# A change to a kernel

A Trainium2 kernel in raw Bass. Each change is traced through the code before it is run; then its result is given, and at the end why.

## The inputs

From the reference program:

~~~python
kernel_name = 'mk_adj_ffn_d1_adj_r2_523c96'
~~~

The reference program's inputs, by name, type and shape:

~~~text
x: float32 [4096, 512]
adj: float32 [4096, 4096]
L0_gnn_key: float32 [4096, 512]
L0_gnn_value: float32 [4096, 512]
L0_gnn_Wq: float32 [512, 512]
L0_gnn_bq: float32 [512]
L0_gnn_Wk: float32 [512, 512]
L0_gnn_bk: float32 [512]
L0_gnn_Wv: float32 [512, 512]
L0_gnn_bv: float32 [512]
L0_gnn_Wm: float32 [512, 512]
L0_gnn_bm: float32 [512]
L0_ffn_Wg: float32 [512, 8]
L0_ffn_bg: float32 [8]
L0_ffn_We: float32 [8, 512, 512]
L0_ffn_be: float32 [8, 512]
~~~

## The kernel

This version passes the check below. Parts that the changes do not touch are left out, as marked.

~~~python
from contextlib import ExitStack
import concourse.bass as bass
from concourse import mybir
F32 = mybir.dt.float32
F16 = mybir.dt.float16
U32 = mybir.dt.uint32
ALU = mybir.AluOpType
ACT = mybir.ActivationFunctionType
AX_X = mybir.AxisListType.X
P = 128
NEG = -1e9
THRESHOLD = 1e-5
EPS = 1e-5
WS = 16.0
def graph_attention_moe_kernel(nc, x, adj, keyT, valueT, Wq, bq, Wk, bk, Wv, bv, WmT, bm, Wg, bg, WeT, be, outs):
    N, D = x.shape
    E = WeT.shape[0]
    KC = D // P
    T = N // P
    GT = D // P
# ... lines 21 to 23 left out
    C = N // CW
    MT = CW // P
    HALVES = len(outs)
    TH = T // HALVES
    NH = N // HALVES
    REGION = TH + 1
    DUMMY = E * REGION
# ... lines 31 to 35 left out
    TOKS = 16
    ROW = D + 2
    RING = 16
    YB = 4
    BEHIND = 3
# ... lines 41 to 43 left out
    TABLE_STEPS = 25
    assert TOKS % RING == 0 and len(OF_HALF) == SEQ and LEAD + PAIRS == BLOCKS and (T % HALVES) == 0
    PIECES = 4
    WP = D // 2
    assert E * 2 == TH and E == C and CW == D
# ... lines 49 to 55 stand in the diff
            return ctx.enter_context(nc.sbuf_tensor(name, shape, dt))
        def sem(name):
            return ctx.enter_context(nc.semaphore(name))
        key_region = sb("key_region", [P, 2 * KC * N], F16)
        val_region = sb("val_region", [P, 2 * T * D], F16)
        work = sb("work", [P, WORK], F32)
# ... lines 62 to 65 left out
        raw = val_region[:, 0:8 * KC * D].bitcast(F32).rearrange("p (w k d) -> p w k d", w=4, k=KC)
        wq_raw, wk_raw, wv_raw, wmT_raw = (raw[:, i] for i in range(4))
        w_split = val_region[:, 8 * KC * D:16 * KC * D].rearrange("p (w h k d) -> p w h k d", w=4, h=2, k=KC)
        wq, wk, wv, wmT = (w_split[:, i] for i in range(4))
        taken = [0]
        def carve(words):
            at = taken[0]
            taken[0] += words
            assert taken[0] <= WORK, taken
            return work[:, at:at + words]
        foldA = carve(KC * D).bitcast(F16).rearrange("p (h k d) -> p h k d", h=2, k=KC)
        foldV = carve(KC * D).bitcast(F16).rearrange("p (h k d) -> p h k d", h=2, k=KC)
        key_in = carve(KC * GW).rearrange("p (k n) -> p k n", k=KC)
        val_in = carve(KC * GW).rearrange("p (k n) -> p k n", k=KC)
        x_in = carve(GT * D).rearrange("p (t d) -> p t d", t=GT)
        vT = carve(KC * GW).bitcast(F16).rearrange("p (h k n) -> p h k n", h=2, k=KC)
        xnT = carve(KC * GW).bitcast(F16).rearrange("p (h k n) -> p h k n", h=2, k=KC)
        r_junk = carve(D)
        q_out = carve(KC * GW).bitcast(F16).rearrange("p (t h k n) -> p t h k n", t=GT, h=2, k=KC)
        g_row = carve(D)
# ... lines 86 to 89 left out
        taken[0] = 0
        w = carve(N)
        p_split = carve(N).bitcast(F16).rearrange("p (c h n) -> p c (h n)", c=C, h=2)
        adj_in = carve(ADJ * CW).rearrange("p (c n) -> p c n", c=ADJ)
        pT = carve(PTR * MT * P).bitcast(F16).rearrange("p (b f n) -> p b f n", b=PTR, f=2 * MT)
        s_adj = carve(2 * CW).rearrange("p (b n) -> p b n", b=2)
        prob = carve(2 * CW).rearrange("p (b n) -> p b n", b=2)
        q_in = carve(KC * P).bitcast(F16).rearrange("p (h k n) -> p h k n", h=2, k=KC)
        row_split = carve(D).bitcast(F16)
        row_hi_part, row_lo_part = row_split[:, 0:D], row_split[:, D:2 * D]
        ynT = carve(KC * P).bitcast(F16).rearrange("p (f n) -> p f n", f=2 * KC)
# ... lines 101 to 109 stand in the diff
        k_real = q1_words[0:1, BLOCKS * E:BLOCKS * E + BLOCKS]
        is_spare = q1_words[0:1, BLOCKS * E + BLOCKS:BLOCKS * E + 2 * BLOCKS]
        later = q1_words[:, 0:P]
        passed = q1_words[:, P:P + 2 * E].rearrange("p (i e) -> p i e", i=2)
        assert BLOCKS * (E + 2) <= KC * P
        taken[0] = 0
        be_all = carve(E * D).rearrange("p (e d) -> p e d", e=E)
        tokT = carve(YB * KC * P).bitcast(F16).rearrange("p (b h k n) -> p b h k n", b=YB, h=2, k=KC)
        y_tmp = carve(2 * D).rearrange("p (b d) -> p b d", b=2)
        assert taken[0] <= 12288
        moe_words = val_region[:, :].bitcast(F32)
        y_out = moe_words[:, 0:RING * D].rearrange("p (b d) -> p b d", b=RING)
        tok_in = [work[:, at:at + ROW] for at in range(12288, 12288 + YB * ROW, ROW)]
        tok_in += [moe_words[:, at:at + ROW] for at in range(RING * D, RING * D + (TOKS - YB) * ROW, ROW)]
        row_last = moe_words[:, RING * D + (TOKS - YB) * ROW:RING * D + (TOKS - YB + 1) * ROW]
        assert len(tok_in) == TOKS and 12288 + YB * ROW <= 14848
        ident = sb("ident", [P, P], F32)
        ones = sb("ones", [P, P], F32)
        neg_half = sb("neg_half", [P, GT], F32)
        c_row = sb("c_row", [P, D], F32)
# ... lines 130 to 142 left out
        moments = sb("moments", [P, GT, 2], F32)
        var_eps = sb("var_eps", [P, GT], F32)
        rstd = sb("rstd", [P, GT], F32)
# ... lines 146 to 165 left out
        tri = sb("tri", [P, P], F32)
        tri_half = sb("tri_half", [P, P], F16)
        ones_half = sb("ones_half", [P, P], F16)
        row_ids = sb("row_ids", [P, TH], F32)
# ... lines 170 to 176 stand in the diff
        slots_u = sb("slots_u", [P, 2], U32)
        gate_last = sb("gate_last", [P, 2], F32)
        slots_last = sb("slots_last", [P, 2], U32)
        blocks_u = sb("blocks_u", [P, E], U32)
# ... lines 181 to 209 left out
        slots = [nc.dram_tensor(f"slots{h}", ((DUMMY + 1) * P, ROW), F32, kind="Internal").ap() for h in range(HALVES)]
# ... lines 211 to 270 left out
        exp_done = sem("exp_done")
        p_hi = sem("p_hi")
# ... lines 273 to 285 left out
        we_loaded = [sem(f"we_loaded{e}") for e in range(E)]
# ... lines 287 to 293 left out
        row_hi = sem("row_hi")
# ... lines 295 to 300 left out
        gate_step = sem("gate_step")
        egap_done = sem("egap_done")
        pick_step = sem("pick_step")
        rank_mm = sem("rank_mm")
        slot_step = sem("slot_step")
        gate_put = sem("gate_put")
        slotted = sem("slotted")
        tables_step = sem("tables_step")
        slots_reset = sem("slots_reset")
        tables_done = sem("tables_done")
        overlaps_done = sem("overlaps_done")
        padded = [sem(f"padded{h}") for h in range(HALVES)]
        tok_loaded = [sem(f"tok_loaded{b}") for b in range(TOKS)]
        tok_meta = sem("tok_meta")
        tokT_mm = sem("tokT_mm")
        tokT_hi = sem("tokT_hi")
        tokT_lo = sem("tokT_lo")
        y_mm = sem("y_mm")
# ... lines 319 to 324 stand in the diff
            def __init__(self, first):
                self.first, self.h = first, OF_HALF[first]
                self.at = OF_HALF[:first].count(self.h) + self.h * BLOCKS
                self.b2, self.bank, self.b8, self.b16 = first % 2, first % YB, first % RING, first % TOKS
            def count(self, back=0):
                return self.first - back + 1
            def uses(self, n, back=0):
                return (self.first - back) // n + 1
            def added(self, back):
                return self.uses(RING, back) * 16 + PRIMED
            def has(self, back):
                return self.first >= back
            def beside(self, back):
                return self.has(back) and OF_HALF[self.first - back] == self.h
# ... lines 339 to 344 left out
        def _(sp):
# ... lines 346 to 349 left out
            with nc.allow_non_contiguous_dma(reason="small bias columns"):
# ... lines 351 to 353 left out
                sp.dma_start(bg_all[:, :], bg.rearrange("(a e) -> a e", a=1).to_broadcast([P, E])).then_inc(b_loaded, 16)
            sp.dma_start(bm_row, bm.rearrange("(a d) -> a d", a=1)).then_inc(b_loaded, 16)
            def load_group(g):
                sp.dma_start(val_in, valueT_v[:, :, bass.ds(g * GW, GW)]).then_inc(val_loaded, 16)
                sp.dma_start(x_in, x_groups[:, bass.ds(g * GT, GT), :]).then_inc(x_loaded, 16)
                sp.dma_start(key_in, keyT_v[:, :, bass.ds(g * GW, GW)]).then_inc(key_loaded, 16)
            load_group(0)
            with sp.Fori(0, G - 1) as g:
                sp.wait_ge(val_lo, g + 1)
                sp.dma_start(val_in, valueT_v[:, :, bass.ds(g * GW + GW, GW)]).then_inc(val_loaded, 16)
                sp.wait_ge(xnT_mm, g * GT + GT)
                sp.wait_ge(r_done, g * GT + GT)
                sp.dma_start(x_in, x_groups[:, bass.ds(g * GT + GT, GT), :]).then_inc(x_loaded, 16)
                sp.wait_ge(key_lo, g + 1)
                sp.dma_start(key_in, keyT_v[:, :, bass.ds(g * GW + GW, GW)]).then_inc(key_loaded, 16)
                sp.wait_ge(proj_lo, g * 8 + 8)
                sp.dma_start(q_dram[bass.ds(g * GT, GT)].rearrange("t p f -> p t f"),
# ... lines 371 to 385 left out
            def residual_io(t, h):
# ... lines 387 to 389 left out
                sp.dma_start(out_tiles[h][t - h * TH], x1_out).then_inc(x1_stored, 16)
# ... lines 391 to 394 left out
            def turn_probs(t, c):
                sp.wait_ge(p_lo, t * C + c + 1)
                settle()
                if not (is0(t) and c < PTR):
# ... lines 399 to 405 left out
            def attend_io(t, h=None, last=False):
                turn_probs(t - 1, 0)
                turn_probs(t - 1, 1)
                adjacency(t, 4)
                adjacency(t, 5)
                turn_probs(t - 1, 2)
                adjacency(t, 6)
                turn_probs(t - 1, 3)
                if h is not None:
                    residual_io(t - 2, h)
                adjacency(t, 7)
                for c in range(ADJ, C):
                    turn_probs(t - 1, c)
                    if not last and c < C - 1:
                        adjacency(t + 1, c - ADJ)
                    if c == 4 and h is not None:
                        turn_rows(t - 2)
                if not last:
                    sp.wait_ge(s_mm, t * C + C)
                    settle()
                    sp.dma_start(q_in, q_dram[t + 1]).then_inc(q_loaded, 16)
                    adjacency(t + 1, C - 1 - ADJ)
            def pad_regions(h):
                sp.wait_ge(tables_done, h + 1)
                for e in range(E):
                    at = sp.value_load(pad_at[0:1, h, e:e + 1], min_val=0, max_val=(DUMMY - 1) * P)
                    sp.dma_start(slots[h][bass.ds(at, P), :], pad_row[:, :]).then_inc(padded[h], 16)
            for c in range(ADJ, C):
                adjacency(0, c)
            for c in range(ADJ):
                adjacency(1, c)
            attend_io(1)
# ... lines 438 to 453 stand in the diff
                    sp.wait_ge(tokT_mm, st.count(TOKS))
                    sp.wait_ge(tok_meta, st.count(TOKS))
                at = sp.value_load(tab_row[0:1, bass.ds(st.at, 1)], min_val=0, max_val=DUMMY * P)
                sp.dma_start(tok_in[st.b16], slots[st.h][bass.ds(at, P), :]).then_inc(tok_loaded[st.b16], 16)
            def expert_ready(e):
                sp.wait_ge(we_loaded[e], 48)
                sp.sem_inc(we_ready, 1)
            sp.wait_ge(padded[0], 16 * E)
            for b in range(RING):
                sp.wait_ge(y_added[b], PRIMED)
            sp.wait_ge(slotted, 32 * TH)
# ... lines 465 to 467 left out
            sp.wait_ge(tables_done, 1)
# ... lines 469 to 475 left out
            sp.dma_start(out_tiles[1][TH - 1], x1_out).then_inc(x1_stored, 16)
# ... lines 477 to 494 left out
                load_block(st)
            expert_ready(6)
            load_block(lead[23])
            expert_ready(7)
            for st in lead[24:]:
                load_block(st)
            pad_regions(1)
            sp.wait_ge(slotted, 32 * T)
            sp.wait_ge(padded[1], 16 * E)
            for st in rest:
                load_block(st)
            for b in range(RING):
                sp.wait_ge(y_added[b], 16 * len(range(b, SEQ, RING)) + PRIMED)
        @block.gpsimd
        def _(pool):
# ... lines 510 to 518 left out
            nc.gpsimd.memset(tri[:, :], 1.0).then_inc(ident_step, 1)
            nc.gpsimd.memset(pad_row[:, :], 0.0).then_inc(ident_step, 1)
            pool.wait_ge(ident_step, 4)
            nc.gpsimd.affine_select(out=tri[:, :], in_=tri[:, :], compare_op=ALU.is_gt, fill=0.0, base=0,
                                    pattern=[[1, P]], channel_multiplier=-1).then_inc(pads_ready, 1)
            for dst, step, n, base, per_row in ((pad_row[:, D:D + 1], 0, 1, NH, 1), (block_no[:, :], -2, 2, 0, 1), (row_ids[:, :], P, TH, 0, 1),
# ... lines 525 to 528 left out
            for h in range(HALVES):
                for q in range(4):
                    rows = P // 4
                    part = slice(q * rows, (q + 1) * rows)
                    nc.gpsimd.dma_start(outs[h][NH + q * rows:NH + (q + 1) * rows, :], pad_row[part, 0:D]
                                        ).then_inc(y_added[8 * h + 2 * q], 16)
                    nc.gpsimd.dma_start(slots[h][DUMMY * P + q * rows:DUMMY * P + (q + 1) * rows, :], pad_row[part, :]
                                        ).then_inc(y_added[8 * h + 2 * q + 1], 16)
            with pool.Fori(0, G) as g:
                pool.wait_ge(var_done, g + 1)
                nc.gpsimd.tensor_tensor(rstd[:, :], var_eps[:, :], neg_half[:, :], ALU.pow).then_inc(rstd_done, 1)
            def settle():
                pool.sem_inc(wait_passed_pool, 1)
            def inverse_deviation(t):
                pool.wait_ge(yvar_done, t + 1)
                settle()
                nc.gpsimd.tensor_tensor(rstd[:, 0:1], var_eps[:, 0:1], neg_half[:, 0:1], ALU.pow).then_inc(yrstd_done, 1)
            def scatter_row(t, h, i):
                if i:
                    pool.wait_ge(slotted, t * 32 + 16)
# ... lines 549 to 555 stand in the diff
                settle()
                nc.gpsimd.indirect_dma_start(
                    out=slots[h], out_offset=bass.IndirectOffsetOnAxis(ap=where[:, i:i + 1], axis=0),
                    in_=row, in_offset=None).then_inc(slotted, 16)
            def scatter_rows(t, h):
                scatter_row(t, h, 0)
                scatter_row(t, h, 1)
            with pool.Fori(0, TH) as t:
                inverse_deviation(t)
                scatter_rows(t, 0)
            with pool.Fori(TH, T - 2) as t:
                inverse_deviation(t)
                scatter_rows(t, 1)
            inverse_deviation(T - 2)
            inverse_deviation(T - 1)
            def add_block(st):
                pool.wait_ge(y_scaled, st.count())
                settle()
# ... lines 574 to 581 stand in the diff
                        pool.wait_ge(y_added[(st.first - back) % RING], overlap + (st.added(back) - 16))
                        settle()
                nc.gpsimd.indirect_dma_start(
                    out=outs[st.h], out_offset=bass.IndirectOffsetOnAxis(ap=tok_id(st.b16), axis=0),
                    in_=y_out[:, st.b8, :], in_offset=None, compute_op=ALU.add).then_inc(y_added[st.b8], 16)
            for b in range(RING):
                pool.wait_ge(y_added[b], PRIMED)
                settle()
            pool.wait_ge(x1_stored, 16 * TH)
# ... lines 591 to 602 left out
        def _(act):
            def split_weights(pairs, loaded):
                for o in range(KC):
                    act.wait_ge(loaded[o], 32)
                    for dst, src in pairs:
                        nc.scalar.activation(dst[:, 0, o, :], src[:, o, :], ACT.Copy, scale=WS).then_inc(w_hi, 1)
            split_weights(((wq, wq_raw), (wk, wk_raw)), wqk_loaded)
            split_weights(((wv, wv_raw), (wmT, wmT_raw)), wvm_loaded)
            for i in range(2 * KC):
                act.wait_ge(fold_mm, i + 1)
                dst = (foldA if i < KC else foldV)[:, 0, i % KC, :]
                nc.scalar.activation(dst, ps[:, i, :], ACT.Copy, scale=1.0 / WS).then_inc(fold_hi, 1)
            def split_values(g):
                act.wait_ge(val_loaded, g * 16 + 16)
                if not is0(g):
                    act.wait_ge(proj_mm, g * 8 - 4)
                nc.scalar.activation(vT[:, 0], val_in, ACT.Copy).then_inc(val_hi, 1)
            def project(g, last=False):
                def turned(s):
                    act.wait_ge(xnT_mm, g * GT + s + 1)
                    if s == 0 and not is0(g):
                        act.wait_ge(proj_mm, g * 8)
                    nc.scalar.activation(xnT[:, 0, :, s * P:(s + 1) * P],
                                         tr_bank(s).rearrange("p (k n) -> p k n", k=KC), ACT.Copy).then_inc(xnT_hi, 1)
                for s in range(GT):
                    act.wait_ge(proj_mm, g * 8 + s + 1)
                    nc.scalar.activation(v[:, 0, g * GT + s, :], mm_bank(s), ACT.Copy).then_inc(proj_hi, 1)
# ... lines 630 to 633 left out
                for j in range(KC):
                    if j == (0 if last else 1):
                        act.wait_ge(key_loaded, g * 16 + 16)
                        nc.scalar.activation(kT[:, g, 0], key_in, ACT.Copy).then_inc(key_hi, 1)
                    act.wait_ge(proj_mm, g * 8 + 4 + j + 1)
                    if j == 0 and not is0(g):
# ... lines 640 to 645 left out
            with act.Fori(1, G - 1) as g:
                project(g)
            project(G - 1, last=True)
            def absolute(t, c):
                act.wait_ge(s_read, t * C + c + 1)
                if not is0(t):
                    act.wait_ge(p_hi, t * C - C + c + 1)
                nc.scalar.activation(w[:, c * CW:(c + 1) * CW], s_adj[:, c % 2, :], ACT.Abs).then_inc(abs_done, 1)
            def exponent(t, c):
                if c == 0:
                    act.wait_ge(bias_done, t + 1)
                if not (is0(t) and c < 2):
                    act.wait_ge(p_lo, t * C + c - 1)
                nc.scalar.activation(prob[:, c % 2, :], w[:, c * CW:(c + 1) * CW], ACT.Exp,
                                     bias=exp_bias[:, :], scale=1.0 / SS,
                                     accum_out=sum_part[:, c:c + 1]).then_inc(exp_done, 1)
                if not is0(t):
                    act.wait_ge(pT_loaded[c % PTR], (t - 1) * 16 * (C // PTR) + 16 * (c // PTR + 1))
                nc.scalar.activation(p_split[:, c, 0:CW], w[:, c * CW:(c + 1) * CW], ACT.Exp,
                                     bias=exp_bias[:, :], scale=1.0 / SS).then_inc(p_hi, 1)
# ... lines 666 to 677 left out
            def piece_high(i, q):
                act.wait_ge(piece_loaded, i * (PIECES * 16) + (q + 1) * 16)
                if not (is0(i) and q == 0):
                    act.wait_ge(piece_stored, i * (PIECES * 16) + q * 16)
                nc.scalar.activation(we_halves[:, 0, :], we_stage, ACT.Copy, scale=WS).then_inc(piece_hi, 1)
            def load_expert(e):
# ... lines 684 to 691 stand in the diff
                    exponent(t - 1, c)
                if stores:
                    store_piece(t - 3, 3)
                if splits:
                    load_piece(t - 2, 0)
                absolute(t, 0)
                if last:
                    load_expert(0)
                exponent(t - 1, 4)
                absolute(t, 1)
                if last:
                    load_expert(1)
                for c in range(5, C):
                    exponent(t - 1, c)
                absolute(t, 2)
                if splits:
                    piece_high(t - 2, 0)
                absolute(t, 3)
                if last:
                    load_expert(2)
                if splits:
                    store_piece(t - 2, 0)
                    load_piece(t - 2, 1)
                if routes:
                    split_rows(t - 2)
                absolute(t, 4)
                if splits:
                    piece_high(t - 2, 1)
                absolute(t, 5)
                if splits:
                    store_piece(t - 2, 1)
                    load_piece(t - 2, 2)
                absolute(t, 6)
                if splits:
                    piece_high(t - 2, 2)
                    store_piece(t - 2, 2)
                    load_piece(t - 2, 3)
                if routes and not last:
                    gap_exponent(t - 2)
                absolute(t, 7)
                if splits:
                    piece_high(t - 2, 3)
            def split_rows(t):
# ... lines 735 to 741 stand in the diff
            attend(1, False)
            attend(2, True, True)
            with act.Fori(3, TH + 2) as t:
                attend(t, True, True, True)
            attend(TH + 2, True, stores=True)
            with act.Fori(TH + 3, T - 1) as t:
                attend(t, True)
            act.wait_ge(piece_stored, 16 * PIECES * 2 * E)
            attend(T - 1, True)
            for c in range(C):
                exponent(T - 1, c)
# ... lines 753 to 760 stand in the diff
                if st.has(YB):
                    act.wait_ge(y_mm, st.count(YB))
                nc.scalar.activation(tokT[:, st.bank, 0], tokT_bank(st.b2).rearrange("p (k n) -> p k n", k=KC),
                                     ACT.Copy).then_inc(tokT_hi, 1)
            def block_gate(st):
                act.wait_ge(y_biased, st.count())
                if st.has(RING):
                    act.wait_ge(y_added[st.b8], st.added(RING))
                nc.scalar.activation(y_out[:, st.b8, :], y_tmp[:, st.b2, :], ACT.Copy,
# ... lines 770 to 774 left out
            for st in lead:
                block_hi(st.ahead())
                block_gate(st)
                if st.first == 0:
# ... lines 779 to 786 stand in the diff
                    gap_exponent(T - 1)
            for st in rest:
                if st.first + AHEAD < SEQ:
                    block_hi(st.ahead())
                block_gate(st)
        @block.vector
        def _(dve):
            def settle():
                dve.sem_inc(wait_passed, 1)
            nc.vector.memset(ones[:, :], 1.0).then_inc(ones_ready, 1)
# ... lines 797 to 811 left out
            for wide, col in ((bk_wide, bk_col), (bv_wide, bv_col)):
                for k in range(KC):
                    nc.vector.tensor_scalar(wide[:, 0, k, :], ones[:, :], col[:, k:k + 1], None, ALU.mult)
            nc.vector.tensor_copy(bq_split[:, :, 0], bq_col[:, :]).then_inc(b_hi, 1)
            dve.wait_ge(b_hi, 1)
            for wide, col in ((bk_wide, bk_col), (bv_wide, bv_col)):
                for k in range(KC):
                    nc.vector.scalar_tensor_tensor(wide[:, 1, k, :], ones[:, :], col[:, k:k + 1], wide[:, 0, k, :],
# ... lines 820 to 846 left out
            def spread(g):
# ... lines 848 to 853 left out
                for s in range(GT):
                    last = nc.vector.bn_aggr(moments[:, s, :], stats[:, s, :])
                last.then_inc(moments_done, 1)
                dve.wait_ge(moments_done, g + 1)
                nc.vector.tensor_scalar(var_eps[:, :], moments[:, :, 1], EPS, None, ALU.add).then_inc(var_done, 1)
            def normalize(g):
                dve.wait_ge(rstd_done, g + 1)
                for s in range(GT):
                    nc.vector.tensor_scalar(x_in[:, s, :], x_in[:, s, :], moments[:, s, 0:1], rstd[:, s:s + 1],
                                            ALU.subtract, ALU.mult).then_inc(xn_done, 1)
            def project(g, last=False):
# ... lines 865 to 869 left out
                def key_bias(s):
                    dve.wait_ge(xn_done, g * GT + s + 1)
                    if not (is0(g) and s == 0):
# ... lines 873 to 886 left out
                nc.vector.tensor_copy(r_all[:, bass.ds(g * GT, GT)], r_tmp[:, :]).then_inc(r_kept, 1)
# ... lines 888 to 907 left out
            with dve.Fori(1, G - 1) as g:
# ... lines 909 to 911 left out
            def row_consts(t):
                nc.vector.tensor_copy(r_cur[:, :], r_all[:, bass.ds(t, 1)]).then_inc(rcur_done, 1)
# ... lines 914 to 933 left out
            def low_half(t, c):
                dve.wait_ge(p_hi, t * C + c + 1)
                nc.vector.tensor_tensor(p_split[:, c, CW:2 * CW], prob[:, c % 2, :], p_split[:, c, 0:CW],
                                        ALU.subtract).then_inc(p_lo, 1)
            def inverse_sum(t):
                dve.wait_ge(exp_done, t * C + C)
# ... lines 940 to 946 left out
            def residual(t):
# ... lines 948 to 950 left out
                if not is0(t):
                    dve.wait_ge(x1_stored, t * 16)
                nc.vector.scalar_tensor_tensor(x1_out, o_last if isl(t, T) else o_bank, inv_sum[:, :], x_res, ALU.mult,
# ... lines 954 to 960 left out
            def route_stats(t):
                dve.wait_ge(x1_done, t + 1)
                nc.vector.bn_stats(stats[:, 0, :], x1_out).then_inc(ystats_done, 1)
                dve.wait_ge(ystats_done, t + 1)
                settle()
                nc.vector.bn_aggr(moments[:, 0, :], stats[:, 0, :]).then_inc(ymom_done, 1)
                dve.wait_ge(ymom_done, t + 1)
# ... lines 968 to 982 stand in the diff
                def step(ins):
                    n[0] += 1
                    ins.then_inc(done, 1)
                    dve.wait_ge(done, t * per_tile + n[0])
# ... lines 987 to 998 left out
                step(nc.vector.max_index(top_idx[:, :], top8[:, :], logits[:, :]))
                step(nc.vector.tensor_copy(top_idx_f[:, :], top_idx[:, :]))
                step(nc.vector.tensor_tensor(gap[:, :], top8[:, 1:2], top8[:, 0:1], ALU.subtract))
            def route_gates(t):
                gates = gate_last if isl(t, T) else gate
                step = stepper(gate_step, t, GATE_STEPS, 6)
                dve.wait_ge(egap_done, t + 1)
                step(nc.vector.tensor_scalar(den[:, :], egap[:, :], 1.0, None, ALU.add))
                step(nc.vector.reciprocal(gates[:, 0:1], den[:, :]))
                step(nc.vector.tensor_tensor(gates[:, 1:2], gates[:, 0:1], egap[:, :], ALU.mult))
                step = stepper(pick_step, t, PICK_STEPS)
                nc.vector.tensor_scalar(pick[:, 0, :], iota_e[:, :], top_idx_f[:, 0:1], None, ALU.is_equal)
                step(nc.vector.tensor_scalar(pick[:, 1, :], iota_e[:, :], top_idx_f[:, 1:2], None, ALU.is_equal))
                step(nc.vector.tensor_tensor(picked[:, :], pick[:, 0, :], pick[:, 1, :], ALU.add))
            def route_slots(t, h):
                step = stepper(slot_step, t, SLOT_STEPS)
                dve.wait_ge(rank_mm, t + 1)
                step(nc.vector.tensor_tensor(slot_of[:, :], rank_bank, next_slot[:, :], ALU.add))
                for i in range(2):
                    step(nc.vector.tensor_tensor_reduce(out=slot_junk[:, :], in0=pick[:, i, :], in1=slot_of[:, :],
# ... lines 1019 to 1025 stand in the diff
            row0 = slice(0, 1)
            def count_blocks(h):
                step = stepper(tables_step, h, TABLE_STEPS)
                nc.vector.tensor_copy(pad_at[row0, h, :], next_slot[row0, :])
                step(nc.vector.scalar_tensor_tensor(blocks_u[:, :], next_slot[:, :], float(P - 1),
# ... lines 1031 to 1035 left out
                step(nc.vector.tensor_copy(blocks_f[0][:, Z:], blocks_u[:, :]))
                nc.vector.tensor_scalar(region_gap[:, :], blocks_f[0][:, Z:], -1.0, float(REGION), ALU.mult, ALU.add)
            def sum_blocks(h):
                step = stepper(tables_step, h, TABLE_STEPS, 4)
                for i, back in enumerate((1, 2, 4)):
                    src, dst = blocks_f[i % 2], blocks_f[(i + 1) % 2]
                    step(nc.vector.tensor_tensor(dst[:, Z:], src[:, Z:], src[:, Z - back:Z - back + E], ALU.add))
                if h:
                    step(nc.vector.tensor_scalar(nd[:, :], blocks_f[1][:, Z + E - 1:Z + E], -1.0, float(BLOCKS), ALU.mult, ALU.add))
                    nc.vector.tensor_scalar(k_real[:, :], iota_k[:, :], nd[row0, :], None, ALU.subtract)
                    nc.vector.tensor_scalar(spans[:, 2:4], block_no[:, :], nd[:, :], None, ALU.subtract)
                    step(nc.vector.tensor_scalar(blocks_f[0][:, Z:], blocks_f[1][:, Z:], nd[:, :], None, ALU.add))
                else:
                    nc.vector.tensor_copy(spans[:, 2:4], block_no[:, :])
            def spread_blocks(h):
                step = stepper(tables_step, h, TABLE_STEPS, 9 if h else 7)
                ends, k_of = (blocks_f[0], k_real) if h else (blocks_f[1], iota_k)
                per_step = lambda row: row.rearrange("p (a e) -> p a e", a=1).to_broadcast([1, BLOCKS, E])
                step(nc.vector.tensor_tensor(behind[:, :, :],
                                             iota_k[:, :].rearrange("p (b a) -> p b a", a=1).to_broadcast([1, BLOCKS, E]),
                                             per_step(ends[row0, Z:]), ALU.is_ge))
                step(nc.vector.reduce_sum(tab_f[:, 1, :], behind[:, :, :], AX_X))
                step(nc.vector.tensor_tensor(behind[:, :, :], behind[:, :, :], per_step(region_gap[row0, :]), ALU.mult))
                step(nc.vector.reduce_sum(tab_f[:, 0, :], behind[:, :, :], AX_X))
                step(nc.vector.tensor_tensor(tab_f[:, 0, :], tab_f[:, 0, :], k_of[:, :], ALU.add))
            def mark_blocks(h):
                step = stepper(tables_step, h, TABLE_STEPS, 14 if h else 12)
                if h:
                    step(nc.vector.tensor_scalar(is_spare[:, :], tab_f[:, 0, :], 0.0, None, ALU.is_lt))
                    step(nc.vector.scalar_tensor_tensor(tab_f[:, 0, :], is_spare[:, :], float(DUMMY + BLOCKS), tab_f[:, 0, :],
                                                        ALU.mult, ALU.add))
                step(nc.vector.tensor_scalar(tab_f[:, 0, :], tab_f[:, 0, :], float(DUMMY), None, ALU.min))
                of_half = slice(h * BLOCKS, (h + 1) * BLOCKS)
                nc.vector.tensor_scalar(tab_row[:, of_half], tab_f[:, 0, :], float(P), None, ALU.mult)
                nc.vector.tensor_scalar(tab_expert[:, of_half], tab_f[:, 1, :], float(E - 1), None, ALU.min
                                        ).then_inc(tables_done, 1)
            def span_blocks(h):
                step = stepper(tables_step, h, TABLE_STEPS, 17 if h else 13)
                for i, x in enumerate((x_k, x_ahead)):
                    last = nc.vector.tensor_scalar(passed[:, i, :], blocks_f[1][:, Z:], x, None, ALU.is_le)
                step(last)
                for i, at in enumerate((at_k, at_ahead)):
                    step(nc.vector.tensor_tensor_reduce(out=slot_junk[:, :], in0=passed[:, i, :], in1=region_gap[:, :],
                                                        scale=1.0, scalar=0.0, op0=ALU.mult, op1=ALU.add, accum_out=at))
                for x, at in ((x_k, at_k), (x_ahead, at_ahead)):
                    last = nc.vector.tensor_scalar(at, at, x, float(P), ALU.add, ALU.mult)
# ... lines 1082 to 1088 stand in the diff
                if h:
                    step(nc.vector.scalar_tensor_tensor(span, at_k, 0.0, span, ALU.is_lt, ALU.max))
                else:
                    step(nc.vector.scalar_tensor_tensor(span, last_tile, float(TH * E), span, ALU.is_ge, ALU.max))
# ... lines 1093 to 1107 stand in the diff
                    low_half(t - 1, c)
                row_consts(t)
                times_adj(t, 0)
                low_half(t - 1, 3)
                mask(t, 0)
# ... lines 1113 to 1127 left out
                if counts:
                    count_blocks(0)
                if h is not None:
                    route_rows(t - 2)
                times_adj(t, 4)
                inverse_sum(t - 1)
                if h is not None:
                    route_low(t - 2, h)
# ... lines 1136 to 1155 stand in the diff
                    route_gates(t - 2)
# ... lines 1157 to 1162 stand in the diff
                    route_slots(t - 2, h)
            attend(1)
            dve.wait_ge(pads_ready, 6)
            nc.vector.tensor_copy(tri_half[:, :], tri[:, :]).then_inc(halves_ready, 1)
            first_slots(0)
# ... lines 1168 to 1174 stand in the diff
                low_half(T - 1, c)
                if c == 0:
                    route_top2(T - 3)
                if c == 2:
                    route_gates(T - 3)
# ... lines 1180 to 1188 left out
            def block_lo(st):
                dve.wait_ge(tok_loaded[st.b16], st.uses(TOKS) * 16)
                if st.has(TOKS):
                    dve.wait_ge(y_added[st.b8], st.added(TOKS))
                nc.vector.tensor_copy(tok_id(st.b16), tok_in[st.b16][:, D:D + 1])
                nc.vector.tensor_copy(tok_gate(st.b16), tok_in[st.b16][:, D + 1:D + 2]).then_inc(tok_meta, 1)
# ... lines 1195 to 1197 left out
            def block_bias(st):
                e = dve.value_load(tab_expert[0:1, bass.ds(st.at, 1)], min_val=0, max_val=E - 1)
                dve.wait_ge(y_mm, st.count())
                if st.has(2):
                    dve.wait_ge(y_scaled, st.count(2))
                nc.vector.scalar_tensor_tensor(y_tmp[:, st.b2, :], y_bank(st.bank), 1.0 / WS, be_all[:, e, :],
# ... lines 1204 to 1208 left out
            dve.wait_ge(tables_done, 1)
            for st in lead:
# ... lines 1211 to 1233 left out
                if st.first == 15:
                    mark_blocks(1)
                if st.first == 16:
                    span_blocks(1)
            dve.wait_ge(tables_done, 2)
# ... lines 1239 to 1243 left out
        def _(pe):
# ... lines 1245 to 1273 left out
            nc.tensor.matmul(ps[:, 1, :], ones[0:1, :], bm_row[:, :], start=True, stop=False)
# ... lines 1275 to 1288 left out
            def project(g):
                def turn(s):
                    pe.wait_ge(xn_done, g * GT + s + 1)
                    if not is0(g):
# ... lines 1293 to 1299 left out
                for s in range(GT):
                    if s == 0:
                        pe.wait_ge(val_lo, g + 1)
                    if not is0(g):
# ... lines 1304 to 1317 left out
            with pe.Fori(1, G) as g:
                project(g)
            assert C == G and not C % 2
            def scores(t, c):
                q = q_in
                if is0(t):
# ... lines 1324 to 1328 left out
                elif c == 0:
                    pe.wait_ge(q_loaded, 16 if is0(t) else t * 16)
                if not (is0(t) and c < SB):
# ... lines 1332 to 1335 left out
            def times_values(t, c):
                pe.wait_ge(pT_loaded[c % PTR], t * 16 * (C // PTR) + 16 * (c // PTR + 1))
                if c == 0 and isl(t, T):
                    pe.wait_ge(s_read, T * C)
                elif c == 0 and not is0(t):
                    pe.wait_ge(x1_done, t)
                bank = o_last if isl(t, T) else o_bank
# ... lines 1343 to 1350 left out
            def gate_logits(t):
                pe.wait_ge(ynT_loaded, t * 16 + 16)
                if not is0(t):
# ... lines 1354 to 1362 left out
            def attend(t, routes):
                scores(t, 0)
                scores(t, 1)
                for c in range(C):
                    if c >= LAG:
                        times_values(t - 1, c - LAG)
                    elif routes:
                        times_values(t - 2, C + c - LAG)
                    if c == 6 and routes:
                        ranks(t - 2)
                    if c + 2 < C:
                        scores(t, c + 2)
                    if c == 4 and routes:
                        gate_logits(t - 2)
# ... lines 1377 to 1379 left out
            attend(1, False)
            pe.wait_ge(wg_lo, 1)
            pe.wait_ge(halves_ready, 1)
            with pe.Fori(2, T - 1) as t:
                attend(t, True)
# ... lines 1385 to 1403 left out
            def turn_block(st):
                pe.wait_ge(tok_loaded[st.b16], st.uses(TOKS) * 16)
                if st.has(2):
# ... lines 1407 to 1411 left out
            def multiply_block(st):
                e = pe.value_load(tab_expert[0:1, bass.ds(st.at, 1)], min_val=0, max_val=E - 1)
                pe.wait_ge(we_ready, e + 1)
                pe.wait_ge(tokT_lo, st.count())
                if st.has(YB):
# ... lines 1417 to 1424 left out
            pe.wait_ge(tables_done, 1)
# ... lines 1426 to 1438 left out
            pe.wait_ge(tables_done, 2)
# ... lines 1440 to 1443 left out
def kernel(x, adj, L0_gnn_key, L0_gnn_value, L0_gnn_Wq, L0_gnn_bq, L0_gnn_Wk, L0_gnn_bk, L0_gnn_Wv, L0_gnn_bv,
# ... lines 1445 to 1449 left out
    laid_out = {
# ... lines 1451 to 1455 left out
        "WeT": np.asarray(L0_ffn_We).transpose(0, 2, 1), "be": L0_ffn_be,
# ... lines 1457 to 1468 left out
~~~

## The check

Each version is built for the chip and then run in the instruction-level simulator with its race detector on. The run must end, and the outputs must be finite and agree with the reference within bounds. A version can fail by a data race, a semaphore race, a deadlock, NaN or inf, wrong values, a read of memory that it has not written, or a refusal by the build. The simulator fills memory that was never written with NaN and refuses most reads of bytes that still belong to an earlier tile.

## Change 1, to the kernel above

~~~diff
--- before.py
+++ after.py
@@ -49,7 +49,7 @@
     PRIMED = 16
     SS = WS * float(N) ** 0.5
     assert D == 512 and GW == 512 and SS == 1024.0
-    WORK = 17922
+    WORK = 17924
     ctx = ExitStack()
     with ctx:
         def sb(name, shape, dt):
@@ -101,9 +101,10 @@
         x_res = carve(D)
         x1_out = carve(D)
         row_buf = carve(ROW)
-        yn, row_id, row_gate = row_buf[:, 0:D], row_buf[:, D:D + 1], row_buf[:, D + 1:D + 2]
         q1_words = carve(KC * P)
         q_in1 = q1_words.bitcast(F16).rearrange("p (h k n) -> p h k n", h=2, k=KC)
+        carve(ROW - KC * P)
+        row_before = work[:, taken[0] - ROW:taken[0]]
         we_stage = q1_words[:, 0:WP]
         we_halves = q1_words[:, WP:2 * WP].bitcast(F16).rearrange("p (h o) -> p h o", h=2)
         behind = q1_words[0:1, 0:BLOCKS * E].rearrange("p (b e) -> p b e", b=BLOCKS)
@@ -170,7 +171,7 @@
         pad_row = sb("pad_row", [P, ROW], F32)
         region_start = sb("region_start", [P, E], F32)
         next_slot = sb("next_slot", [P, E], F32)
-        slots_after = tri[:, :].rearrange("p (t e) -> p t e", t=TH)
+        slots_after = [words[:, :].rearrange("p (t e) -> p t e", t=TH) for words in (tri, ones)]
         slot_of = sb("slot_of", [P, E], F32)
         slot_junk = sb("slot_junk", [P, E], F32)
         slots_f = sb("slots_f", [P, 2], F32)
@@ -319,6 +320,7 @@
         y_biased = sem("y_biased")
         y_scaled = sem("y_scaled")
         y_added = [sem(f"y_added{b}") for b in range(RING)]
+        row_at = lambda t: (row_last if isl(t, T) else row_before if isl(t, T - 1) else row_buf)
         is0 = lambda g: isinstance(g, int) and g == 0
         isl = lambda g, n: isinstance(g, int) and g == n - 1
         class Step:
@@ -438,16 +440,23 @@
             with sp.Fori(2, TH + 2) as t:
                 attend_io(t, 0)
             attend_io(TH + 2, 1)
+            attend_io(TH + 3, 1)
             pad_regions(0)
-            with sp.Fori(TH + 3, T - 1) as t:
+            with sp.Fori(TH + 4, T - 1) as t:
                 attend_io(t, 1)
             attend_io(T - 1, 1, last=True)
+            def load_bias(e):
+                sp.wait_ge(exp_done, (T - 1) * C + e + 1)
+                sp.wait_ge(p_hi, (T - 1) * C + e + 1)
+                sp.dma_start(be_all[:, e, :], be[e:e + 1, :].to_broadcast([P, D])).then_inc(we_loaded[e], 16)
             for c in range(5):
                 turn_probs(T - 1, c)
+                load_bias(c)
                 if c == 3:
                     residual_io(T - 2, 1)
             for c in range(5, C):
                 turn_probs(T - 1, c)
+                load_bias(c)
             turn_rows(T - 2)
             def load_block(st):
                 if st.has(TOKS):
@@ -549,7 +558,7 @@
                 else:
                     pool.wait_ge(slot_step, t * SLOT_STEPS + SLOT_STEPS)
                 settle()
-                row = row_last if isl(t, T) else row_buf
+                row = row_at(t)
                 gates, where = (gate_last, slots_last) if isl(t, T) else (gate, slots_u)
                 nc.gpsimd.tensor_copy(row[:, D + 1:D + 2], gates[:, i:i + 1]).then_inc(gate_put, 1)
                 pool.wait_ge(gate_put, t * 2 + i + 1)
@@ -574,8 +583,9 @@
                 if any(st.beside(back) for back in range(1, BEHIND)):
                     k = st.at - st.h * BLOCKS
                     overlap = pool.value_load(overlaps[k:k + 1, st.h:st.h + 1], min_val=0, max_val=16)
-                if st.has(BEHIND):
-                    pool.wait_ge(y_added[(st.first - BEHIND) % RING], st.added(BEHIND))
+                behind = next((back for back in range(BEHIND, 2 * BEHIND) if st.beside(back)), None)
+                if behind:
+                    pool.wait_ge(y_added[(st.first - behind) % RING], st.added(behind))
                     settle()
                 for back in range(1, BEHIND):
                     if st.beside(back):
@@ -684,8 +694,6 @@
                 act.wait_ge(s_mm, (T - 1) * C + e + 1)
                 for a in range(2):
                     nc.scalar.dma_start(we_parts[:, 2 * e + a], we_dram[2 * e + a]).then_inc(we_loaded[e], 16)
-            def load_bias(e):
-                nc.scalar.dma_start(be_all[:, e, :], be[e:e + 1, :].to_broadcast([P, D])).then_inc(we_loaded[e], 16)
             def attend(t, routes, splits=False, stores=False):
                 last = isl(t, T)
                 for c in range(4):
@@ -735,7 +743,7 @@
                 act.wait_ge(yn_done, t + 1)
                 if not is0(t):
                     act.wait_ge(ynT_loaded, t * 16)
-                nc.scalar.activation(row_hi_part, row_last[:, 0:D] if isl(t, T) else yn, ACT.Copy).then_inc(row_hi, 1)
+                nc.scalar.activation(row_hi_part, row_at(t)[:, 0:D], ACT.Copy).then_inc(row_hi, 1)
             def gap_exponent(t):
                 act.wait_ge(gate_step, t * GATE_STEPS + 6)
                 nc.scalar.activation(egap[:, :], gap[:, :], ACT.Exp).then_inc(egap_done, 1)
@@ -753,8 +761,6 @@
                 if c == 3:
                     gap_exponent(T - 3)
             act.wait_ge(p_hi, T * C)
-            load_bias(0)
-            load_bias(1)
             split_rows(T - 2)
             def block_hi(st):
                 act.wait_ge(tokT_mm, st.count())
@@ -779,8 +785,6 @@
                     split_rows(T - 1)
                 if st.first in (0, 2, 3, 4, 6):
                     load_expert((3, None, 4, 5, 6, None, 7)[st.first])
-                if st.first in (0, 1, 3, 4, 5, 6):
-                    load_bias((2, 3, None, 4, 5, 6, 7)[st.first])
                 if st.first == 1:
                     gap_exponent(T - 2)
                 if st.first == 8:
@@ -968,15 +972,15 @@
                 nc.vector.tensor_scalar(var_eps[:, 0:1], moments[:, 0, 1:2], EPS, None, ALU.add).then_inc(yvar_done, 1)
             def route_rows(t):
                 dve.wait_ge(yrstd_done, t + 1)
-                if not is0(t) and not isl(t, T):
+                if not is0(t) and not isl(t, T) and not isl(t, T - 1):
                     dve.wait_ge(slotted, t * 32)
-                nc.vector.tensor_scalar(row_last[:, 0:D] if isl(t, T) else yn, x1_out, moments[:, 0, 0:1], rstd[:, 0:1],
+                nc.vector.tensor_scalar(row_at(t)[:, 0:D], x1_out, moments[:, 0, 0:1], rstd[:, 0:1],
                                         ALU.subtract, ALU.mult).then_inc(yn_done, 1)
             def route_low(t, h):
                 dve.wait_ge(row_hi, t + 1)
-                last = isl(t, T)
-                nc.vector.tensor_copy(row_last[:, D:D + 1] if last else row_id, row_ids[:, bass.ds(t - h * TH, 1)])
-                nc.vector.tensor_tensor(row_lo_part, row_last[:, 0:D] if last else yn, row_hi_part,
+                row = row_at(t)
+                nc.vector.tensor_copy(row[:, D:D + 1], row_ids[:, bass.ds(t - h * TH, 1)])
+                nc.vector.tensor_tensor(row_lo_part, row[:, 0:D], row_hi_part,
                                         ALU.subtract).then_inc(row_lo, 1)
             def stepper(done, t, per_tile, first=0):
                 n = [first]
@@ -1019,7 +1023,7 @@
                                                         scale=1.0, scalar=0.0, op0=ALU.mult, op1=ALU.add,
                                                         accum_out=slots_f[:, i:i + 1]))
                 step(nc.vector.tensor_tensor(next_slot[:, :], count_bank, next_slot[:, :], ALU.add))
-                nc.vector.tensor_copy(slots_after[:, bass.ds(t - h * TH, 1), :],
+                nc.vector.tensor_copy(slots_after[h][:, bass.ds(t - h * TH, 1), :],
                                       next_slot[:, :].rearrange("p (a e) -> p a e", a=1))
                 step(nc.vector.tensor_copy((slots_last if isl(t, T) else slots_u)[:, :], slots_f[:, :]))
             Z = E // 2
@@ -1082,7 +1086,7 @@
                 step(last)
                 step(nc.vector.tensor_scalar(at_k, at_k, float(P - 1), None, ALU.add))
                 for at, tile in ((at_k, last_tile), (at_ahead, first_tile)):
-                    step(nc.vector.tensor_scalar(later, slots_after.rearrange("p t e -> p (t e)"), at, None, ALU.is_le))
+                    step(nc.vector.tensor_scalar(later, slots_after[h].rearrange("p t e -> p (t e)"), at, None, ALU.is_le))
                     step(nc.vector.reduce_sum(tile, later, AX_X))
                 step(nc.vector.tensor_tensor(span, last_tile, first_tile, ALU.subtract))
                 step(nc.vector.tensor_scalar(span, span, float(TH), None, ALU.is_ge))
@@ -1093,15 +1097,13 @@
                 nc.vector.tensor_scalar(overlaps[:, h:h + 1], span, 16.0, None, ALU.mult
                                         ).then_inc(overlaps_done, 1)
             def first_slots(h):
-                if h:
-                    dve.wait_ge(tables_done, h)
                 nc.vector.tensor_copy(next_slot[:, :], region_start[:, :]).then_inc(slots_reset, 1)
                 dve.wait_ge(slots_reset, h + 1)
             def piece_low(i, q):
                 dve.wait_ge(piece_hi, i * PIECES + q + 1)
                 nc.vector.scalar_tensor_tensor(we_halves[:, 1, :], we_stage, WS, we_halves[:, 0, :],
                                                ALU.mult, ALU.subtract).then_inc(piece_lo, 1)
-            def attend(t, h=None, counts=False):
+            def attend(t, h=None, counts=False, spreads=False):
                 splits = h == 0
                 last = isl(t, T)
                 for c in range(3):
@@ -1136,20 +1138,18 @@
                 mask(t, 4)
                 if splits:
                     piece_low(t - 2, 1)
-                if counts:
+                if spreads:
                     dve.wait_ge(piece_stored, 16 * PIECES * 2 * E)
                     sum_blocks(0)
                 times_adj(t, 5)
                 mask(t, 5)
-                if counts:
+                if spreads:
                     spread_blocks(0)
                 times_adj(t, 6)
                 mask(t, 6)
                 if splits:
                     piece_low(t - 2, 2)
                 if counts:
-                    mark_blocks(0)
-                    span_blocks(0)
                     first_slots(1)
                 if h is not None and not last:
                     route_top2(t - 2)
@@ -1157,6 +1157,9 @@
                 times_adj(t, 7)
                 mask(t, 7)
                 softmax_bias(t)
+                if spreads:
+                    mark_blocks(0)
+                    span_blocks(0)
                 if splits:
                     piece_low(t - 2, 3)
                 if h is not None and not last:
@@ -1168,7 +1171,8 @@
             with dve.Fori(2, TH + 2) as t:
                 attend(t, 0)
             attend(TH + 2, 1, counts=True)
-            with dve.Fori(TH + 3, T - 1) as t:
+            attend(TH + 3, 1, spreads=True)
+            with dve.Fori(TH + 4, T - 1) as t:
                 attend(t, 1)
             attend(T - 1, 1)
             for c in range(5):
~~~

### Trace

1. Hunks in order.
- WORK goes 17922 to 17924. `carve(ROW - KC * P)` adds 2 words, and `row_before` is the 514 words made of `q1_words` plus those two.
- `slots_after` becomes a list: `tri` for half 0, `ones` for half 1.
- `row_at` picks `row_last` (T-1), `row_before` (T-2) or `row_buf`.
- SP peels TH+3 ahead of `pad_regions(0)`, and takes `load_bias` from ACT.
- Pool uses `row_at`; `add_block` picks its older wait among backs 3..5 of the same half.
- ACT loses `load_bias`; `split_rows` uses `row_at`.
- DVE: `route_rows` drops the `slotted` wait for T-2, `first_slots` drops `tables_done`, and the half-0 table work splits over TH+2 and TH+3.

2. Sizes. D=512, so CW=512. E=8 from `E == C` and `E * 2 == TH`, giving TH=16, T=32, N=4096. ROW=514 and KC*P=512, so the extra carve is 2 words and WORK grows by 2. Growth is 8 bytes per partition; the full total cannot be formed from the print. `row_before[:, D:D+2]` is exactly the new pair, written by DVE (`row_ids`) and Pool (gate) before the scatter reads it.

3. Biases. Is `be_all` written over live `w`? `be_all` is words 0..4095 and so is `w`; `be_all[:, e]` is chunk e of 512 words. The printed last readers are the two Exp activations of chunk e at T-1, which increment `exp_done` and `p_hi`; SP waits for both at `(T - 1) * C + e + 1`. `tokT` starts at 4096, outside it. Each `we_loaded[e]` still collects 16 from the bias and 32 from the weights, and the printed wait is for 48. `turn_probs(T-1, c)` already waits for `p_lo`, which follows `p_hi`, so no cycle is added. Closed by those two waits.

4. Half-0 tables. `count_blocks(0)` at TH+2 copies `next_slot` to `pad_at` and reads it for `blocks_u`; `first_slots(1)` later resets it. Sum, spread and span work from `blocks_f` and `region_gap`, first made in `count_blocks`, and mark works from `tab_f`; none reads `next_slot`. `next_slot` is therefore free at the reset. `route_slots(16)` now writes `ones`, leaving `tri` whole for `span_blocks(0)` at TH+3. All 16 tiles of half 1 write `slots_after[1]` before the half-1 tables use it. The early readers of `ones` end in the first phase as printed; later uses, if any, are in omitted lines.

5. Deadlock at `pad_regions(0)`? It waits for `tables_done` 1, raised near the end of DVE's attend(19). SP has by then run `attend_io(19, 1)`, so adjacency 4..7 for tile 19 has been issued. Both loops then start at 20. The order agrees.

6. Scratch at TH+3. ACT's attend(TH+2, stores=True) issues the last piece store, and DVE waits `piece_stored, 16 * PIECES * 2 * E` before `spread_blocks(0)` writes `behind`. Order is kept.

7. `add_block`. In an alternating stretch 0,1,0,1, back 3 is the other half and back 4 the same half: the wait moves to 4, and back 2 keeps its overlap wait. Back 6 was waited by the block two earlier. At 0,1,0,1,1,1 the last block has back 2 dynamic and back 4 waited. Different halves target different `outs`. The name `behind` is local to the function. No missing order.

8. `route_rows(T-2)`. The removed wait was `slotted >= 30*32 = 960`, which meant both scatters of tile 29 had landed. The row is now separate, but did this wait guard anything else? `route_gates(30)` writes `gate` and `route_slots(30)` writes `slots_u`, both still shared with tile 29; only tile 31 has `gate_last` and `slots_last`.

9. `gate`: Pool copies it, increments `gate_put` and waits for it before issuing the scatter. The later `inverse_deviation(30)` raises `yrstd_done`, awaited by `route_rows(30)`. Pool order plus that wait covers the gate reads.

10. `slots_u`: the i=1 scatter of tile 29 takes `where[:, 1:2]` as offsets and signals completion through `slotted` = 960. Pool waits only for 29*32+16 = 944 before issuing it, then goes to `inverse_deviation(30)`. `yrstd_done` shows that DMA was issued, not completed. `route_slots(30)` is printed whole: it waits for `rank_mm` and its own steps, never `slotted`. `rank_mm` comes through PE from DVE picks, and the `ynT_loaded` path through SP `turn_rows`; neither printed wait passes through 960. SP's `slotted, 32 * TH` is 512. So the `slots_u` overwrite is unordered with the offset read if that read belongs to the DMA. The Trainium skill's DMA engine page says SWDGE descriptors are computed by Pool cores and that the full completion increment is the ordering an author has; it does not say when the offsets are read.

11. `row_before` after tile 30. The scatters of tile 30 read `row_before` by DMA, after Pool has passed `inverse_deviation(31)`; their place among the adds is in omitted lines 591 to 602. The half-1 tables then write `q1_words`: `behind` (row 0) in `spread_blocks(1)`, `k_real`, `is_spare`, and `passed` and `later` across 128 partitions in `span_blocks(1)` at `st.first == 16`. Before this change those words did not hold a row. What makes DVE wait for `slotted` 31*32 = 992?

12. Candidates. `route_slots(31)` waits for `rank_mm`; `tables_step` is DVE's own. `block_bias` waits for `y_mm` and `y_scaled`, raised by PE and ACT. `block_lo(16)` and onward wait for `y_added` of block 0 onward, whose adds are not shown to follow tile 30's scatters. SP's `slotted, 32 * T` comes after `pad_regions(1)`, which itself waits for `tables_done` 2, after `spread_blocks(1)`; it orders nothing for DVE there. No printed line orders the DMA read of `row_before` before these writes. Omitted lines 1211 to 1233 could hold a wait; they are unchanged.

13. Weighing. Spaces, counts, biases, half-0 tables and add order hold. Two write-after-read hazards stay open on the printed lines: `slots_u` against tile 29's second scatter, and the `q1_words` scratch against tile 30's scatters. Values would probably come out right in time order, so the expected first failure is the race detector's report, the `slots_u` one met earlier if it counts. The forecast is a data race, tempered by the omitted DVE lines.

Verdict before the run: it fails with a data race (chance of passing: 42 in 100).

### Result

The version failed with a data race.

~~~text
RaceCondition: Single-core race (core 0)
WRITE(slots_u) without proper synchronization with prior op READ(slots_u) that updates slotted to 960, but this WRITE only waited on slotted >= 944.
Prior Instruction I-2489 :  PL DMACopy out=[dt.float32@slots1_set:[[514, 17536], [1, 514]]] in=[dt.float32@work_set+16896:[[17924, 128], [1, 514]], dt.uint32@slots_u_set+1:[[2, 128], [1, 1]], R[Pool_last_index_2487]] queue=qPoolDynamic mode=Copy oob_is_err=True cce_op=AluOpType.bypass single_packet=False ant_dge_precooked=False  update:S[slotted]+=16
Current Instruction I-7428 : DVE TensorCopy out=[dt.uint32@slots_u_set:[[2, 128], [1, 2]]] in=[dt.float32@slots_f_set:[[2, 128], [1, 2]]]  update:S[slot_step]++1
~~~

## Trying a fix

Step 10 found it: DVE's `slots_u` copy for tile 30 is ordered behind `slotted` 944, while tile 29's second scatter ends at 960. `route_slots` must wait for 960; the same wait at tile 31, for 992, covers the `row_before` hazard of steps 11 and 12.

~~~diff
--- before.py
+++ after.py
@@ -1026,4 +1026,6 @@
                 nc.vector.tensor_copy(slots_after[h][:, bass.ds(t - h * TH, 1), :],
                                       next_slot[:, :].rearrange("p (a e) -> p a e", a=1))
+                if isl(t, T - 1) or isl(t, T):
+                    dve.wait_ge(slotted, t * 32)
                 step(nc.vector.tensor_copy((slots_last if isl(t, T) else slots_u)[:, :], slots_f[:, :]))
             Z = E // 2
~~~

The offset overwrite now follows count 960, and DVE's half-1 scratch writes follow 992. Each tile's own scatters need the `slot_step` raised after its wait, so uncounted increments are ordered after it. The early row write stays free. The main risk is deadlock at 992, if Pool's left-out lines put tile 30's scatters behind an add that needs later DVE work; that is unlikely. A hidden race elsewhere is also possible. Chance of passing: 71 in 100.

The patched version passed the check.

The run confirms that waiting for 960 before the shared index tile is rewritten closes the reported race, and that neither wait deadlocks. The patched version was not run on a chip. It cures the fault and keeps the early row write. "`route_slots` must wait for 960" is too narrow: a DVE wait at any point after the `slot_step` increments of tile 29, which Pool needs for that tile's scatters, and before that copy would serve. Placed earlier, it would deadlock. The tile 31 wait also holds DVE until tile 30's scatters have completed; its need is unproven, since no run tested it alone.

## Why change 1 failed

The rule comes from the checker's message: an indirect DMA's read of its offsets lasts until its completion increment, so issue order on Pool does not free the index tile. Before the change, the `slotted` wait in `route_rows` protected that tile as well as the row. The Trainium skill's DMA engine page makes the completion semaphore the ordering an author has; harm on a chip is unclear.

The trace in hindsight. The forecast of a data race was right. Steps 8 and 10 decided it and hold. One derivation, in step 2, is wrong but harmless: `E == C` and `E * 2 == TH` do not fix E at 8; `SS == 1024.0` gives N = 4096, and from that C = 8, E = 8, TH = 16 and T = 32, the values the step used. The result settles step 10's doubt: the checker ends the offset read at the DMA's completion. The second suspicion, steps 11 and 12 (`row_before` under the half-1 tables), rested partly on left-out lines; the message does not reach it and it was not run alone. The patched version waits for 992 in `route_slots(31)`. The half-1 tables need the `next_slot` that this call leaves, so their scratch writes very likely follow that wait, though some of the calls, that of `route_slots(31)` among them, stand in left-out lines.

To carry over. When a buffer is split so that a wait can be dropped, list every other buffer that wait protected; here the index tile of the same indirect DMA was still shared.
